# A change to a kernel

A Trainium2 kernel in raw Bass. Each change is traced through the code before it is run; then its result is given, and at the end why.

## The inputs

The reference program's inputs, by name, type and shape:

~~~text
x: float32 [8, 100, 256]
ctx_1024: float32 [8, 361, 256]
mask_Bx1x1xS2_bk0: bool [8, 1, 1, 361]
L0_xattn_Wq: float32 [256, 256]
L0_xattn_Wk: float32 [256, 256]
L0_xattn_Wv: float32 [256, 256]
L0_xattn_Wo: float32 [256, 256]
L0_xattn_rel_bias: float32 [16, 32]
L0_ffn_w_gate: float32 [768, 256]
L0_ffn_w_up: float32 [768, 256]
L0_ffn_w_down: float32 [256, 768]
~~~

## The kernel

This version passes the check below. Parts that the changes do not touch are left out, as marked.

~~~python
from contextlib import ExitStack
import numpy as np
import concourse.bass as bass
from concourse import mybir
ALU = mybir.AluOpType
ACT = mybir.ActivationFunctionType
AX = mybir.AxisListType
F32 = mybir.dt.float32
F32R = mybir.dt.float32r
BF16 = mybir.dt.bfloat16
I16 = mybir.dt.int16
U16 = mybir.dt.uint16
U8 = mybir.dt.uint8
RMAX = bass.bass_isa.ReduceOp.max
P = 128
B, TQ, TK, DM = 8, 100, 361, 256
H, DK = 16, 16
GH = 4
NG = H // GH
NI = B * NG
NH = NI * GH
KC = DM // P
NT = 3
KT = (TK + NT - 1) // NT
TKE = TK + TK % 2
TKP = NT * KT
HW = 4 * DK
PW = 2 * (HW + DK)
NTOK = B * TQ
HALF = NTOK // 2
FF = 768
FC = FF // P
WBLK = 32
NBLK = FC * DM // WBLK
NREL = TQ + TK - 1
NBUCKET = 32
MASKED = float(2.0 ** 100)
LN_EPS = 1e-5
PRODUCTS = [(0, 0), (0, 1), (1, 0)]
ACT_QMAX = 32767.0
W_QMAX = 7.0
MIN_SCALE = 1e-12
UBITS = 65536.0
ROUND = 1.5 * 2.0 ** 23
FAR_FROM = [8, 12, 16, 23, 32, 46, 64, 91]
def bucket_of(rel):
    dist = abs(rel)
    bucket = dist if dist < 8 else 7 + sum(dist >= d for d in FAR_FROM)
    return bucket + (NBUCKET // 2 if rel > 0 else 0)
def build(nc, x, ctxT, mask, wqT, wkT, wvT, woT, relT, w_gate, w_up, w_down, onehot, hmask, ident, out):
    rel_row = nc.dram_tensor("rel_row", [H, NREL], F32, kind="Internal")
    with ExitStack() as ctx:
        def sb(name, shape, dt=F32):
            return ctx.enter_context(nc.sbuf_tensor(name, shape, dt))
        def sem(name):
            return ctx.enter_context(nc.semaphore(name))
        bank = [ctx.enter_context(nc.psum_tensor(f"bank{n}", [P, 512], F32)) for n in range(8)]
# ... lines 58 to 60 left out
        region_ffw = sb("region_ffw", [P, 3 * FC * DM])
        region_w = sb("region_w", [P, 3 * KC * DM])
# ... lines 63 to 66 left out
        x_sb = sb("x_sb", [TQ, B, DM])
# ... lines 68 to 70 left out
        ident_sb = sb("ident_sb", [P, P])
# ... lines 72 to 77 left out
        ffw = region_ffw[:].rearrange("p (m n) -> p m n", m=3)
# ... lines 79 to 81 left out
        xn = region_x[0:TQ, :].rearrange("p (b d) -> p b d", b=B)
# ... lines 83 to 93 left out
        attnT = region_xT[:].rearrange("p (s n) -> p s n", s=NI // 2)
        stats = sb("stats", [TQ, B, 6])
        mv = sb("mv", [TQ, B, 2])
        veps = sb("veps", [TQ, B])
        rstd = sb("rstd", [TQ, B])
# ... lines 99 to 102 left out
        part = sb("part", [P, 5, 2 * FC])
        amax = sb("amax", [P, 5])
        gmax = sb("gmax", [P, 5])
        scl = sb("scl", [P, 5, 4])
        unit = sb("unit", [P, 2])
        wT = region_k[:, 0:6 * FC * DM].rearrange("p (m s n) -> p m s n", m=3, s=2)
        xq = region_q[:, 0:2 * KC * NTOK].rearrange("p (s k n) -> p s k n", s=2, k=KC)
        oq = [t[:, 0:FC * NTOK].rearrange("p (k n) -> p k n", k=FC) for t in (region_q, region_k)]
        gate, up = (t[:, 0:FC * NTOK].rearrange("p (c n) -> p c n", c=FC) for t in (region_ctx, region_bias))
        g_int, u_int = (region_v[:, m * FC * NTOK // 2:(m + 1) * FC * NTOK // 2].bitcast(I16).rearrange("p (c n) -> p c n", c=FC)
                        for m in range(2))
        s_int = region_ffw[:, 0:FC * NTOK // 2].bitcast(U16).rearrange("p (c n) -> p c n", c=FC)
        x_int = region_ffw[:, FC * NTOK // 2:(FC + KC) * NTOK // 2].bitcast(I16).rearrange("p (c n) -> p c n", c=KC)
# ... lines 116 to 118 left out
        dve_step, pool_step = sem("dve_step"), sem("pool_step")
        ln_var, ln_rstd, xn_done = sem("ln_var"), sem("ln_rstd"), sem("xn_done")
# ... lines 121 to 126 left out
        pt_ready = sem("pt_ready")
        o_ready, rsum_done, attn_done = sem("o_ready"), sem("rsum_done"), sem("attn_done")
        tail_pe, tail_act, tail_dve = sem("tail_pe"), sem("tail_act"), sem("tail_dve")
        amax_ready, gmax_ready, scale_ready = sem("amax_ready"), sem("gmax_ready"), sem("scale_ready")
        sig_ready, sint_ready = sem("sig_ready"), sem("sint_ready")
        XT_BEFORE, Q_BEFORE = 3, 4
        def of_batch(b):
            return [("k", b, m) for m in range(KC)] + [("v", b, t) for t in range(NT)]
# ... lines 135 to 141 left out
        def on_dve(n):
            return jobs[n][0] in ("q", "k")
        def dve_after(n):
            return sum(on_dve(m) for m in range(n + 1))
# ... lines 146 to 155 left out
        P_WO, P_XT, P_GU = 9 + B // 2, 9 + B, 9 + B + 4 * FC
        A_GU = 9 + B // 2
        T_RES = 9 + B // 2
        T_XT = T_RES + 1
        T_O = T_XT + 1
        T_OUT = T_O
        FILLS = 7
        SCALES_AFTER, ROUND_AFTER = (2, 3, 4), (4, 5, 6)
        block = ctx.enter_context(nc.Block())
        @block.sync
        def _(sp):
            sp.dma_start(onehot_sb[:], onehot).then_inc(loaded["const"], 16)
            sp.dma_start(rel_sb[:], relT).then_inc(loaded["const"], 16)
            sp.dma_start(wk_sb, wkT.rearrange("(c p) m -> p c m", p=P)).then_inc(loaded["wk"], 16)
            for b in range(B):
                sp.dma_start(ctxT_sb[:, b], ctxT[:, b]).then_inc(ctx_loaded[b], 16)
            sp.wait_ge(act_evac, first_job["rel"] + 1)
            sp.dma_start(rel_row.ap(), relrow_sb[:]).then_inc(relrow_stored, 16)
            sp.wait_ge(relrow_stored, 16)
            window = bass.AP(rel_row, 0, [[1, TQ], [NREL, H], [1, TK]])
            sp.dma_start(bias_sb[:], window).then_inc(bias_loaded, 16)
            for c in range(B // 2):
                sp.wait_ge(tail_dve, T_OUT + c + 1)
                sp.dma_start(out[:, 2 * c:2 * c + 2, :], x_sb[:, 2 * c:2 * c + 2, :]).then_inc(out_stored, 16)
            sp.wait_ge(out_stored, 16 * (B // 2))
        @block.gpsimd
        def _(pool):
            steps = [0]
            def link(ins):
                steps[0] += 1
                ins.then_inc(pool_step, 1)
                pool.wait_ge(pool_step, steps[0])
            pool.dma_start(mask_u8, mask.rearrange("b n -> (b n)").partition_broadcast(TQ)).then_inc(loaded["mask"], 16)
            nc.gpsimd.memset(mhalf[:], -0.5).then_inc(fill_done, 1)
            nc.gpsimd.memset(kst[:, :, TK:].bitcast(F32), 0.0).then_inc(fill_done, 1)
            nc.gpsimd.memset(amax[:], 0.0).then_inc(fill_done, 1)
            def rsqrt_of_var(n):
                pool.wait_ge(ln_var, n)
                link(nc.gpsimd.tensor_scalar(veps[:], mv[:, :, 1], LN_EPS, None, ALU.add))
                nc.gpsimd.tensor_tensor(rstd[:], veps[:], mhalf[:], ALU.pow).then_inc(ln_rstd, 1)
            rsqrt_of_var(1)
            pool.wait_ge(loaded["mask"], 16)
            nc.gpsimd.tensor_scalar(mask_add[:].rearrange("p b n -> p (b n)"), mask_u8, -1.0, MASKED,
                                    ALU.add, ALU.mult).then_inc(mask_done, 1)
            def prepare(b, g, i):
                u = g % 2
                pool.wait_ge(loaded["const"], 64)
                if not (isinstance(i, int) and i < 2):
                    pool.wait_ge(scores_ready, i * GH - GH)
                nc.gpsimd.tensor_tensor(
                    qm[:, u, 0], qh[:, bass.ds(i, 1), :].bitcast(F32).to_broadcast([P, GH, TQ]),
                    hmask_sb[:].unsqueeze(2).to_broadcast([P, GH, TQ]), ALU.mult).then_inc(qm_high, 1)
                pool.wait_ge(mask_done, 1)
                if not (isinstance(i, int) and i < 2):
                    pool.wait_ge(z_done, i * GH - GH)
                nc.gpsimd.tensor_tensor(
                    mbias[:, u], bias_sb[:, g * GH:(g + 1) * GH, :],
                    mask_add[:, bass.ds(b, 1), :].to_broadcast([TQ, GH, TK]), ALU.add).then_inc(bias_ready, 1)
            def blocks(m):
                return ffw[:, m, :].rearrange("p (n k) -> p n k", k=WBLK)
            for m in range(3):
                pool.wait_ge(winv_done, m + 1)
                nc.gpsimd.tensor_tensor(blocks(m), blocks(m), winv[:, m, :].unsqueeze(2).to_broadcast([P, NBLK, WBLK]),
                                        ALU.mult).then_inc(wdiv_done, 1)
            for m in range(3):
                pool.wait_ge(wround_done, m + 1)
                nc.gpsimd.tensor_tensor(blocks(m), blocks(m), wscale[:, m, :].unsqueeze(2).to_broadcast([P, NBLK, WBLK]),
                                        ALU.mult).then_inc(ffw_done, 1)
            pool.wait_ge(job_done, last_job["xT"] + 1)
            pairs = v_st[:].rearrange("p u t a w -> p (u t a) w")
            for at, n, value in ((0, 2 * DK, 0.0), (2 * DK, DK, 1.0), (3 * DK, HW, 0.0), (HW + 3 * DK, DK, 1.0)):
                nc.gpsimd.memset(pairs[:, :, at:at + n], value).then_inc(fill_done, 1)
            pool.wait_ge(act_evac, last_job["q"] + 1)
            pool.wait_ge(dve_evac, dve_after(last_job["q"]))
            pool.wait_ge(bias_loaded, 16)
            pool.wait_ge(job_done, half_used)
            for g in range(NG):
                prepare(0, g, g)
            with nc.gpsimd.Fori(1, B) as b:
                for g in range(NG):
                    prepare(b, g, b * NG + g)
            rsqrt_of_var(2)
            for n in range(5):
                pool.wait_ge(amax_ready, n + 1)
                nc.gpsimd.partition_all_reduce(gmax[:, n:n + 1], amax[:, n:n + 1], P, RMAX).then_inc(gmax_ready, 1)
        @block.tensor
        def _(pe):
# ... lines 243 to 291 left out
            def weigh(p, j):
                i = p * 2 + j // GH
                u, pair, second = j // GH, j % GH // 2, j % 2
                o = bank[6 + u][pair * HW:(pair + 1) * HW, 0:TQ]
                pe.wait_ge(pt_ready, p * 8 + j + 1)
                if j % GH == 0:
                    pe.wait_ge(v_ready, i + 1)
                    if not (isinstance(i, int) and i < 2):
                        pe.wait_ge(attn_done, i - 1)
                for t in range(NT):
                    mm = nc.tensor.matmul(o, v_st[:, u, t, pair, second * HW:(second + 1) * HW],
                                          pT[:, j % 4, t * TQ:(t + 1) * TQ],
                                          start=(not second and t == 0), stop=(bool(second) and t == NT - 1))
                mm.then_inc(o_ready, 1)
            def two_steps(p, last):
                static = isinstance(p, int)
                for j in range(8):
                    if not (last and j + 3 >= 8):
                        m = p * 8 + (j + 3)
                        jj = (j + 3) % 8
                        scores(None, jj, m, p * 2 + (j + 3) // GH, static and m < 4)
                    n = p * 8 + j
                    bk = bank[4 + j % 2]
                    pe.wait_ge(prob_ready, n + 1)
                    if not (static and n < 2):
                        pe.wait_ge(pt_ready, n - 1)
                    for t in range(NT):
                        mm = nc.tensor.transpose(bk[0:KT, t * TQ:(t + 1) * TQ], prob[:, j % 4, t * KT:(t + 1) * KT],
                                                 ident_sb[0:TQ, 0:TQ])
                    mm.then_inc(t_ready, 1)
                    if j > 0:
                        weigh(p, j - 1)
                    elif not (static and p == 0):
                        weigh(p - 1, 7)
# ... lines 326 to 334 left out
            pe.wait_ge(ffw_done, 3)
            pe.wait_ge(z_done, NH)
            pe.wait_ge(pt_ready, NH)
            pe.wait_ge(attn_done, NI)
            for r in range(9):
                m, c = r // 3, r % 3
                if r >= 8:
                    pe.wait_ge(tail_dve, r - 7)
                for j in range(4):
                    t = 4 * c + j
                    at = (t % FC) * DM + (t // FC) * P if m < 2 else (t % KC) * FF + (t // KC) * P
                    mm = nc.tensor.transpose(bank[r % 8][:, j * P:(j + 1) * P], ffw[:, m, at:at + P], ident_sb[:])
                mm.then_inc(tail_pe, 1)
            pe.wait_ge(loaded["wo"], 16)
            pe.wait_ge(tail_dve, 9)
            for c in range(B // 2):
                for j in range(2):
                    for k in range(KC):
                        mm = nc.tensor.matmul(bank[4 + c][0:TQ, j * DM:(j + 1) * DM], attnT[:, (2 * c + j) * KC + k, :],
                                              wo_sb[:, k, :], start=(k == 0), stop=(k == KC - 1))
                mm.then_inc(tail_pe, 1)
            for c in range(B // 2):
                pe.wait_ge(xn_done, B // 2 + c + 1)
# ... lines 358 to 361 left out
                mm.then_inc(tail_pe, 1)
            pe.wait_ge(tail_dve, T_XT)
            for r in range(4 * FC):
                m, fc, hf = r // (2 * FC), r // 2 % FC, r % 2
                pe.wait_ge(tail_act, A_GU + max(r - 7, 0))
# ... lines 367 to 371 left out
                mm.then_inc(tail_pe, 1)
            pe.wait_ge(tail_act, A_GU + 4 * FC)
            for c in range(B // 2):
                pe.wait_ge(tail_dve, T_O)
                for j in range(2):
                    for k in range(FC):
                        for ws, xs in PRODUCTS:
                            mm = nc.tensor.matmul(bank[c][0:TQ, j * DM:(j + 1) * DM], oq[xs][:, k, (2 * c + j) * TQ:(2 * c + j + 1) * TQ],
                                                  wT[:, 2, ws, k * DM:(k + 1) * DM], start=(k == 0 and (ws, xs) == PRODUCTS[0]),
                                                  stop=(k == FC - 1 and (ws, xs) == PRODUCTS[-1]))
                mm.then_inc(tail_pe, 1)
        @block.scalar
        def _(act):
            act.dma_start(x_sb[:], x).then_inc(loaded["x"], 16)
            act.dma_start(ident_sb[:], ident).then_inc(loaded["const"], 16)
            act.dma_start(hmask_sb[:], hmask).then_inc(loaded["const"], 16)
            act.dma_start(wv_sb[:], wvT.rearrange("(c p) m -> p c m", p=P)).then_inc(loaded["wv"], 16)
            act.dma_start(wq_sb, wqT.rearrange("(c p) g m -> p c g m", p=P)).then_inc(loaded["wq"], 16)
            act.dma_start(ffw[:, 0, :].rearrange("p (c i) -> p c i", c=FC),
                          w_gate.rearrange("(c p) i -> p c i", p=P)).then_inc(loaded["ffw"], 16)
# ... lines 392 to 426 left out
            def two_steps(p, last):
                for j in range(8):
                    n = p * 8 + j
                    if not (last and j == 7):
                        exponent(p, (j + 1) % 8, n + 1)
                    act.wait_ge(t_ready, n + 1)
                    if not (isinstance(n, int) and n < 4):
                        act.wait_ge(o_ready, n - 3)
                    nc.scalar.copy(pT[:, j % 4, :], bank[4 + j % 2][0:KT, 0:NT * TQ]).then_inc(pt_ready, 1)
                    if j == 1:
                        stage_values(p * 2 + 1, 1)
                    if j == 5 and not last:
                        stage_values(p * 2 + 2, 0)
            act.wait_ge(fill_done, FILLS)
            act.wait_ge(act_evac, len(jobs))
            stage_values(0, 0)
            exponent(0, 0, 0)
# ... lines 444 to 447 left out
            for r in range(9):
                act.wait_ge(tail_pe, r + 1)
                nc.scalar.copy(wT[:, r // 3, 0, r % 3 * 512:(r % 3 + 1) * 512], bank[r % 8][:]).then_inc(tail_act, 1)
            act.wait_ge(tail_pe, P_XT)
            act.wait_ge(scale_ready, 1)
            for c in range(B // 2):
                nc.scalar.activation(x_int[:, :, 2 * c * TQ:2 * (c + 1) * TQ],
                                     bank[c][:, 0:4 * TQ].rearrange("p (k n) -> p k n", k=KC),
                                     ACT.Copy, scale=scl[:, 0, 2:3]).then_inc(tail_act, 1)
            def gate_up(r):
                m, fc, hf = r // (2 * FC), r // 2 % FC, r % 2
                act.wait_ge(tail_pe, P_XT + r + 1)
                nc.scalar.copy((gate, up)[m][:, fc, hf * HALF:(hf + 1) * HALF], bank[r % 8][:, 0:HALF]).then_inc(tail_act, 1)
            for r in range(4 * FC):
                gate_up(r)
            act.wait_ge(scale_ready, 2)
            for fc in range(FC):
                act.wait_ge(sint_ready, fc + 1)
                nc.scalar.activation(gate[:, fc, :], g_int[:, fc, :], ACT.Sigmoid,
                                     scale=scl[:, 1, 1:2]).then_inc(sig_ready, 1)
        @block.vector
        def _(dve):
            steps = [0]
            def link(ins):
                steps[0] += 1
                ins.then_inc(dve_step, 1)
                dve.wait_ge(dve_step, steps[0])
            def variance(rep):
                for b in range(B):
                    if rep:
                        if b % 2 == 0:
                            dve.wait_ge(tail_pe, 9 + b // 2 + 1)
                            link(nc.vector.tensor_tensor(x_sb[:, b:b + 2, :], bank[4 + b // 2][0:TQ, :].rearrange("p (j d) -> p j d", j=2),
                                                         x_sb[:, b:b + 2, :], ALU.add))
                            dve.sem_inc(tail_dve, 1)
                    ins = nc.vector.bn_stats(stats[:, b, :], x_sb[:, b, :])
                link(ins)
                for b in range(B):
                    ins = nc.vector.bn_aggr(mv[:, b, :], stats[:, b, :])
                ins.then_inc(ln_var, 1)
            def normalize_tokens(rep):
                dve.wait_ge(ln_rstd, rep + 1)
                for b in range(B):
                    ins = nc.vector.tensor_scalar(xn[:, b, :], x_sb[:, b, :], mv[:, b, 0:1], rstd[:, b:b + 1],
                                                  ALU.subtract, ALU.mult)
                    if b % 2 == 1:
                        ins.then_inc(xn_done, 1)
            def weight_scales(m):
                link(nc.vector.tensor_reduce(wmax[:, m, :], ffw[:, m, :].rearrange("p (n k) -> p n k", k=WBLK), AX.X, ALU.max,
                                             apply_absolute_value=True))
                link(nc.vector.tensor_scalar(wscale[:, m, :], wmax[:, m, :], 1.0 / W_QMAX, MIN_SCALE, ALU.mult, ALU.max))
                nc.vector.reciprocal(winv[:, m, :], wscale[:, m, :]).then_inc(winv_done, 1)
            def round_weights(m):
                dve.wait_ge(wdiv_done, m + 1)
                link(nc.vector.tensor_scalar(ffw[:, m, :], ffw[:, m, :], ROUND, -ROUND, ALU.add, ALU.add))
                nc.vector.tensor_scalar(ffw[:, m, :], ffw[:, m, :], W_QMAX, -W_QMAX - 1.0, ALU.min, ALU.max).then_inc(wround_done, 1)
            dve.wait_ge(loaded["x"], 16)
            variance(0)
            for n, (kind, a, c) in enumerate(jobs):
                if not on_dve(n):
                    continue
                bk = bank[n % 8]
                dve.wait_ge(act_evac, n + 1)
                if kind == "q":
                    part_of = [t[:].rearrange("p (b g) q -> p b g q", g=NG)[:, c * B // 2:(c + 1) * B // 2, a, :] for t in (qh, ql)]
# ... lines 513 to 520 left out
                if (kind, c) == ("k", KC - 1):
                    if a == 0:
                        normalize_tokens(0)
                    if a in SCALES_AFTER:
                        dve.wait_ge(loaded["ffw"], 48)
                        weight_scales(SCALES_AFTER.index(a))
                    if a in ROUND_AFTER:
# ... lines 528 to 547 left out
            def normalize(i, u, s):
                dve.wait_ge(o_ready, i * GH + GH)
                o = bank[6 + u]
                nc.vector.reciprocal(rsum[:, u, :], o[:, 0:TQ]).then_inc(rsum_done, 1)
                dve.wait_ge(rsum_done, i + 1)
                for pair in range(2):
                    values, sums = pair * HW, pair * HW + 2 * DK
                    rows = (2 * u + pair) * 2 * DK
                    ins = nc.vector.tensor_tensor(
                        attnT[rows:rows + 2 * DK, bass.ds(s, 1), :].rearrange("p a n -> p (a n)"), o[values:values + 2 * DK, 0:TQ],
                        rsum[sums:sums + 2 * DK, u, :], ALU.mult)
                ins.then_inc(attn_done, 1)
            def two_steps(p, last):
                for j in range(8):
                    if not (last and j + 2 >= 8):
                        biased((j + 2) % 8, p * 8 + j + 2, p * 2 + (j + 2) // GH)
                    if j == 1 and not (isinstance(p, int) and p == 0):
                        normalize(p * 2 - 1, 1, p - 1)
                    if j == 5:
                        normalize(p * 2, 0, p)
                    if j % GH == 2 and not last:
                        mask_low(p * 2 + 2 + j // GH, j // GH)
# ... lines 570 to 581 left out
            for r in range(9):
                dve.wait_ge(tail_act, r + 1)
                wcols = slice(r % 3 * 512, (r % 3 + 1) * 512)
                nc.vector.tensor_tensor(wT[:, r // 3, 1, wcols], bank[r % 8][:], wT[:, r // 3, 0, wcols].bitcast(F32),
                                        ALU.subtract).then_inc(tail_dve, 1)
            variance(1)
            normalize_tokens(1)
            def scale_of(n, s_in):
                t, s, inv, f = (scl[:, n, c:c + 1] for c in range(4))
                dve.wait_ge(gmax_ready, n + 1)
                if s_in is None:
                    link(nc.vector.tensor_scalar(s, gmax[:, n:n + 1], 1.0 / ACT_QMAX, MIN_SCALE, ALU.mult, ALU.max))
                    nc.vector.reciprocal(inv, s).then_inc(scale_ready, 1)
                    return
                link(nc.vector.tensor_scalar(t, gmax[:, n:n + 1], s_in, 1.0 / ACT_QMAX, ALU.mult, ALU.mult))
                link(nc.vector.tensor_scalar(s, t, MIN_SCALE, None, ALU.max))
                link(nc.vector.reciprocal(inv, s))
                link(nc.vector.tensor_tensor(f, inv, s_in, ALU.mult))
                dve.sem_inc(scale_ready, 1)
            dve.wait_ge(xn_done, B)
            nc.vector.tensor_reduce(amax[0:TQ, 0:1], xn[:], AX.XY, ALU.max, apply_absolute_value=True).then_inc(amax_ready, 1)
            scale_of(0, None)
            dve.wait_ge(tail_act, A_GU)
            link(nc.vector.tensor_copy(xq[:, 0], x_int[:]))
            nc.vector.tensor_tensor(xq[:, 1], x_int[:], xq[:, 0].bitcast(F32), ALU.subtract).then_inc(tail_dve, 1)
            def maxima(n, m):
                for r in range(2 * FC):
                    dve.wait_ge(tail_act, A_GU + m * 2 * FC + r + 1)
                    ins = nc.vector.tensor_reduce(part[:, n, r:r + 1], (gate, up)[m][:, r // 2, r % 2 * HALF:(r % 2 + 1) * HALF],
                                                  AX.X, ALU.max, apply_absolute_value=True)
                link(ins)
                nc.vector.tensor_reduce(amax[:, n:n + 1], part[:, n, 0:2 * FC], AX.X, ALU.max).then_inc(amax_ready, 1)
            maxima(1, 0)
            scale_of(1, scl[:, 0, 1:2])
            for fc in range(FC):
                nc.vector.tensor_scalar(g_int[:, fc, :], gate[:, fc, :], scl[:, 1, 3:4], None, ALU.mult).then_inc(sint_ready, 1)
            maxima(2, 1)
            scale_of(2, scl[:, 0, 1:2])
            for fc in range(FC):
                nc.vector.tensor_scalar(u_int[:, fc, :], up[:, fc, :], scl[:, 2, 3:4], None, ALU.mult)
            for fc in range(FC):
                dve.wait_ge(sig_ready, fc + 1)
                link(nc.vector.tensor_scalar(s_int[:, fc, :], gate[:, fc, :], UBITS, None, ALU.mult))
                link(nc.vector.tensor_tensor(gate[:, fc, :], g_int[:, fc, :], s_int[:, fc, :], ALU.mult))
                ins = nc.vector.tensor_reduce(part[:, 3, fc:fc + 1], gate[:, fc, :], AX.X, ALU.max, apply_absolute_value=True)
            link(ins)
            nc.vector.tensor_reduce(amax[:, 3:4], part[:, 3, 0:FC], AX.X, ALU.max).then_inc(amax_ready, 1)
            unit = scl[:, 0, 3:4]
            link(nc.vector.tensor_scalar(unit, scl[:, 1, 1:2], 1.0 / UBITS, None, ALU.mult))
            scale_of(3, unit)
            for fc in range(FC):
                link(nc.vector.tensor_scalar(g_int[:, fc, :], gate[:, fc, :], scl[:, 3, 3:4], None, ALU.mult))
                link(nc.vector.tensor_tensor(up[:, fc, :], g_int[:, fc, :], u_int[:, fc, :], ALU.mult))
                ins = nc.vector.tensor_reduce(part[:, 4, fc:fc + 1], up[:, fc, :], AX.X, ALU.max, apply_absolute_value=True)
            link(ins)
            nc.vector.tensor_reduce(amax[:, 4:5], part[:, 4, 0:FC], AX.X, ALU.max).then_inc(amax_ready, 1)
            unit = scl[:, 0, 0:1]
            link(nc.vector.tensor_tensor(unit, scl[:, 3, 1:2], scl[:, 2, 1:2], ALU.mult))
            scale_of(4, unit)
            for fc in range(FC):
                link(nc.vector.tensor_scalar(g_int[:, fc, :], up[:, fc, :], scl[:, 4, 3:4], None, ALU.mult))
                link(nc.vector.tensor_copy(oq[0][:, fc, :], g_int[:, fc, :]))
                ins = nc.vector.tensor_tensor(oq[1][:, fc, :], g_int[:, fc, :], oq[0][:, fc, :].bitcast(F32), ALU.subtract)
            ins.then_inc(tail_dve, 1)
            for c in range(B // 2):
                dve.wait_ge(tail_pe, P_GU + c + 1)
                nc.vector.scalar_tensor_tensor(
                    out=x_sb[:, 2 * c:2 * c + 2, :].rearrange("p j d -> p (j d)"), in0=bank[c][0:TQ, :],
                    scalar=scl[0:TQ, 4, 1:2], in1=x_sb[:, 2 * c:2 * c + 2, :].rearrange("p j d -> p (j d)"),
                    op0=ALU.mult, op1=ALU.add).then_inc(tail_dve, 1)
def kernel(x, ctx_1024, mask_Bx1x1xS2_bk0, L0_xattn_Wq, L0_xattn_Wk, L0_xattn_Wv, L0_xattn_Wo, L0_xattn_rel_bias,
# ... lines 653 to 680 left out
    for name, a in layout.items():
        a = np.ascontiguousarray(a)
        arrays[f"in_{name}"] = a
        args.append(nc.dram_tensor(f"in_{name}", a.shape, mybir.dt.from_np(a.dtype), kind="ExternalInput").ap())
    out = nc.dram_tensor("out_y", (TQ, B, DM), F32, kind="ExternalOutput").ap()
# ... lines 686 to 689 left out
~~~

## The check

Each version is built for the chip and then run in the instruction-level simulator with its race detector on. The run must end, and the outputs must be finite and agree with the reference within bounds. A version can fail by a data race, a semaphore race, a deadlock, NaN or inf, wrong values, a read of memory that it has not written, or a refusal by the build. The simulator fills memory that was never written with NaN and refuses most reads of bytes that still belong to an earlier tile.

## Change 1, to the kernel above

~~~diff
--- before.py
+++ after.py
@@ -112,7 +112,7 @@
         g_int, u_int = (region_v[:, m * FC * NTOK // 2:(m + 1) * FC * NTOK // 2].bitcast(I16).rearrange("p (c n) -> p c n", c=FC)
                         for m in range(2))
         s_int = region_ffw[:, 0:FC * NTOK // 2].bitcast(U16).rearrange("p (c n) -> p c n", c=FC)
-        x_int = region_ffw[:, FC * NTOK // 2:(FC + KC) * NTOK // 2].bitcast(I16).rearrange("p (c n) -> p c n", c=KC)
+        x_int = region_w[:, 0:KC * NTOK // 2].bitcast(I16).rearrange("p (c n) -> p c n", c=KC)
         loaded = {n: sem(f"loaded_{n}") for n in ("x", "wq", "wk", "wv", "wo", "const", "mask", "ffw")}
         ctx_loaded = [sem(f"ctx_loaded{b}") for b in range(B)]
         relrow_stored, bias_loaded, out_stored = sem("relrow_stored"), sem("bias_loaded"), sem("out_stored")
@@ -126,9 +126,16 @@
         scores_ready, z_done, prob_ready, t_ready = sem("scores_ready"), sem("z_done"), sem("prob_ready"), sem("t_ready")
         pt_ready = sem("pt_ready")
         o_ready, rsum_done, attn_done = sem("o_ready"), sem("rsum_done"), sem("attn_done")
-        tail_pe, tail_act, tail_dve = sem("tail_pe"), sem("tail_act"), sem("tail_dve")
+        wo_made, res_done = sem("wo_made"), sem("res_done")
+        w_turned, w_high, w_low = sem("w_turned"), sem("w_high"), sem("w_low")
+        x_turned, xint_act, xint_dve = sem("x_turned"), sem("xint_act"), sem("xint_dve")
+        x_high, x_low = sem("x_high"), sem("x_low")
         amax_ready, gmax_ready, scale_ready = sem("amax_ready"), sem("gmax_ready"), sem("scale_ready")
-        sig_ready, sint_ready = sem("sig_ready"), sem("sint_ready")
+        gu_made, gu_copied, gint_done = sem("gu_made"), sem("gu_copied"), sem("gint_done")
+        sig_done, sint_done, h_done = sem("sig_done"), sem("sint_done"), sem("h_done")
+        uint_done, hint_done, o_done = sem("uint_done"), sem("hint_done"), sem("o_done")
+        oint_done, o_high, o_low = sem("oint_done"), sem("o_high"), sem("o_low")
+        down_made, y_done = sem("down_made"), sem("y_done")
         XT_BEFORE, Q_BEFORE = 3, 4
         def of_batch(b):
             return [("k", b, m) for m in range(KC)] + [("v", b, t) for t in range(NT)]
@@ -153,12 +160,11 @@
             first_job.setdefault(kind, n)
             last_job[kind] = n
         half_used = jobs.index(("v", 3, NT - 1)) + 1
-        P_WO, P_XT, P_GU = 9 + B // 2, 9 + B, 9 + B + 4 * FC
-        A_GU = 9 + B // 2
-        T_RES = 9 + B // 2
-        T_XT = T_RES + 1
-        T_O = T_XT + 1
-        T_OUT = T_O
+        WGROUPS = 9
+        W_GATE, W_UP = 3, 6
+        GROUPS = 4 * FC
+        def group(r):
+            return r // (2 * FC), r // FC % 2, r % FC
         FILLS = 7
         SCALES_AFTER, ROUND_AFTER = (2, 3, 4), (4, 5, 6)
         block = ctx.enter_context(nc.Block())
@@ -175,9 +181,13 @@
             window = bass.AP(rel_row, 0, [[1, TQ], [NREL, H], [1, TK]])
             sp.dma_start(bias_sb[:], window).then_inc(bias_loaded, 16)
             for c in range(B // 2):
-                sp.wait_ge(tail_dve, T_OUT + c + 1)
+                sp.wait_ge(y_done, 2 * c + 2)
                 sp.dma_start(out[:, 2 * c:2 * c + 2, :], x_sb[:, 2 * c:2 * c + 2, :]).then_inc(out_stored, 16)
             sp.wait_ge(out_stored, 16 * (B // 2))
+        def turned(c):
+            return bank[c][:, 0:4 * TQ].rearrange("p (k n) -> p k n", k=KC)
+        def of_tokens(t, c):
+            return t[:, :, 2 * c * TQ:2 * (c + 1) * TQ]
         @block.gpsimd
         def _(pool):
             steps = [0]
@@ -235,9 +245,11 @@
                 for g in range(NG):
                     prepare(b, g, b * NG + g)
             rsqrt_of_var(2)
-            for n in range(5):
+            def over_partitions(n):
                 pool.wait_ge(amax_ready, n + 1)
                 nc.gpsimd.partition_all_reduce(gmax[:, n:n + 1], amax[:, n:n + 1], P, RMAX).then_inc(gmax_ready, 1)
+            for n in range(5):
+                over_partitions(n)
         @block.tensor
         def _(pe):
             pe.wait_ge(loaded["const"], 64)
@@ -332,54 +344,74 @@
                 two_steps(p, False)
             two_steps(NI // 2 - 1, True)
             weigh(NI // 2 - 1, 7)
+            def turn_weights(r):
+                m, c = r // 3, r % 3
+                bk = bank[4 + r % 4]
+                if r >= 4:
+                    pe.wait_ge(w_low, r - 3)
+                for j in range(4):
+                    n = 4 * c + j
+                    at = (n % FC) * DM + (n // FC) * P if m < 2 else (n % KC) * FF + (n // KC) * P
+                    mm = nc.tensor.transpose(bk[:, j * P:(j + 1) * P], ffw[:, m, at:at + P], ident_sb[:])
+                mm.then_inc(w_turned, 1)
             pe.wait_ge(ffw_done, 3)
+            pe.wait_ge(pt_ready, NH)
             pe.wait_ge(z_done, NH)
-            pe.wait_ge(pt_ready, NH)
-            pe.wait_ge(attn_done, NI)
-            for r in range(9):
-                m, c = r // 3, r % 3
-                if r >= 8:
-                    pe.wait_ge(tail_dve, r - 7)
-                for j in range(4):
-                    t = 4 * c + j
-                    at = (t % FC) * DM + (t // FC) * P if m < 2 else (t % KC) * FF + (t // KC) * P
-                    mm = nc.tensor.transpose(bank[r % 8][:, j * P:(j + 1) * P], ffw[:, m, at:at + P], ident_sb[:])
-                mm.then_inc(tail_pe, 1)
+            turn_weights(0)
+            turn_weights(1)
             pe.wait_ge(loaded["wo"], 16)
-            pe.wait_ge(tail_dve, 9)
             for c in range(B // 2):
+                pe.wait_ge(attn_done, 2 * NG * (c + 1))
                 for j in range(2):
                     for k in range(KC):
-                        mm = nc.tensor.matmul(bank[4 + c][0:TQ, j * DM:(j + 1) * DM], attnT[:, (2 * c + j) * KC + k, :],
+                        mm = nc.tensor.matmul(bank[c][0:TQ, j * DM:(j + 1) * DM], attnT[:, (2 * c + j) * KC + k, :],
                                               wo_sb[:, k, :], start=(k == 0), stop=(k == KC - 1))
-                mm.then_inc(tail_pe, 1)
+                mm.then_inc(wo_made, 1)
+            for r in range(2, 6):
+                turn_weights(r)
             for c in range(B // 2):
+                pe.wait_ge(res_done, c + 1)
                 pe.wait_ge(xn_done, B // 2 + c + 1)
                 for j in range(2):
                     for k in range(KC):
                         mm = nc.tensor.transpose(bank[c][:, (2 * k + j) * TQ:(2 * k + j + 1) * TQ],
                                                  xn[:, 2 * c + j, k * P:(k + 1) * P], ident_sb[0:TQ, 0:TQ])
-                mm.then_inc(tail_pe, 1)
-            pe.wait_ge(tail_dve, T_XT)
-            for r in range(4 * FC):
-                m, fc, hf = r // (2 * FC), r // 2 % FC, r % 2
-                pe.wait_ge(tail_act, A_GU + max(r - 7, 0))
+                mm.then_inc(x_turned, 1)
+            for r in range(6, WGROUPS):
+                turn_weights(r)
+            pe.wait_ge(w_low, W_GATE)
+            for r in range(GROUPS):
+                m, hf, fc = group(r)
+                if fc == 0 and m == 0:
+                    pe.wait_ge(x_low, B // 4 * (hf + 1))
+                if r == 4:
+                    pe.wait_ge(w_low, WGROUPS)
+                if r >= 8:
+                    pe.wait_ge(gu_copied, r - 7)
                 for k in range(KC):
                     for ws, xs in PRODUCTS:
                         mm = nc.tensor.matmul(bank[r % 8][:, 0:HALF], wT[:, m, ws, k * FF + fc * P:k * FF + (fc + 1) * P],
                                               xq[:, xs, k, hf * HALF:(hf + 1) * HALF], start=(k == 0 and (ws, xs) == PRODUCTS[0]),
                                               stop=(k == KC - 1 and (ws, xs) == PRODUCTS[-1]))
-                mm.then_inc(tail_pe, 1)
-            pe.wait_ge(tail_act, A_GU + 4 * FC)
-            for c in range(B // 2):
-                pe.wait_ge(tail_dve, T_O)
-                for j in range(2):
-                    for k in range(FC):
-                        for ws, xs in PRODUCTS:
-                            mm = nc.tensor.matmul(bank[c][0:TQ, j * DM:(j + 1) * DM], oq[xs][:, k, (2 * c + j) * TQ:(2 * c + j + 1) * TQ],
-                                                  wT[:, 2, ws, k * DM:(k + 1) * DM], start=(k == 0 and (ws, xs) == PRODUCTS[0]),
-                                                  stop=(k == FC - 1 and (ws, xs) == PRODUCTS[-1]))
-                mm.then_inc(tail_pe, 1)
+                mm.then_inc(gu_made, 1)
+            def down(b, k, ws, xs):
+                first, final = (k == 0 and (ws, xs) == PRODUCTS[0]), (k == FC - 1 and (ws, xs) == (0, 1))
+                return nc.tensor.matmul(bank[b][0:TQ, 0:DM], oq[xs][:, k, b * TQ:(b + 1) * TQ],
+                                        wT[:, 2, ws, k * DM:(k + 1) * DM], start=first, stop=final)
+            pe.wait_ge(gu_copied, GROUPS)
+            for k in range(FC - 1):
+                pe.wait_ge(o_high, k + 1)
+                for b in range(B):
+                    down(b, k, 0, 0)
+                    down(b, k, 1, 0)
+                pe.wait_ge(o_low, k + 1)
+                for b in range(B):
+                    down(b, k, 0, 1)
+            pe.wait_ge(o_low, FC)
+            for b in range(B):
+                down(b, FC - 1, 0, 0)
+                down(b, FC - 1, 1, 0)
+                down(b, FC - 1, 0, 1).then_inc(down_made, 1)
         @block.scalar
         def _(act):
             act.dma_start(x_sb[:], x).then_inc(loaded["x"], 16)
@@ -445,26 +477,45 @@
             with nc.scalar.Fori(1, NI // 2 - 1) as p:
                 two_steps(p, False)
             two_steps(NI // 2 - 1, True)
-            for r in range(9):
-                act.wait_ge(tail_pe, r + 1)
-                nc.scalar.copy(wT[:, r // 3, 0, r % 3 * 512:(r % 3 + 1) * 512], bank[r % 8][:]).then_inc(tail_act, 1)
-            act.wait_ge(tail_pe, P_XT)
+            def weights_high(r):
+                act.wait_ge(w_turned, r + 1)
+                nc.scalar.copy(wT[:, r // 3, 0, r % 3 * 512:(r % 3 + 1) * 512], bank[4 + r % 4][:]).then_inc(w_high, 1)
+            for r in range(6):
+                weights_high(r)
             act.wait_ge(scale_ready, 1)
+            for c in range(B // 4):
+                act.wait_ge(x_turned, c + 1)
+                nc.scalar.activation(of_tokens(x_int, c), turned(c), ACT.Copy, scale=scl[:, 0, 2:3]).then_inc(xint_act, 1)
             for c in range(B // 2):
-                nc.scalar.activation(x_int[:, :, 2 * c * TQ:2 * (c + 1) * TQ],
-                                     bank[c][:, 0:4 * TQ].rearrange("p (k n) -> p k n", k=KC),
-                                     ACT.Copy, scale=scl[:, 0, 2:3]).then_inc(tail_act, 1)
-            def gate_up(r):
-                m, fc, hf = r // (2 * FC), r // 2 % FC, r % 2
-                act.wait_ge(tail_pe, P_XT + r + 1)
-                nc.scalar.copy((gate, up)[m][:, fc, hf * HALF:(hf + 1) * HALF], bank[r % 8][:, 0:HALF]).then_inc(tail_act, 1)
-            for r in range(4 * FC):
-                gate_up(r)
+                if c < B // 4:
+                    act.wait_ge(xint_act, c + 1)
+                else:
+                    act.wait_ge(xint_dve, c - B // 4 + 1)
+                nc.scalar.copy(of_tokens(xq[:, 0], c), of_tokens(x_int, c)).then_inc(x_high, 1)
+            for r in range(6, WGROUPS):
+                weights_high(r)
+            def copy_group(r):
+                m, hf, fc = group(r)
+                act.wait_ge(gu_made, r + 1)
+                nc.scalar.copy((gate, up)[m][:, fc, hf * HALF:(hf + 1) * HALF], bank[r % 8][:, 0:HALF]).then_inc(gu_copied, 1)
+            for r in range(2 * FC + 2):
+                copy_group(r)
             act.wait_ge(scale_ready, 2)
             for fc in range(FC):
-                act.wait_ge(sint_ready, fc + 1)
-                nc.scalar.activation(gate[:, fc, :], g_int[:, fc, :], ACT.Sigmoid,
-                                     scale=scl[:, 1, 1:2]).then_inc(sig_ready, 1)
+                act.wait_ge(gint_done, fc + 1)
+                nc.scalar.activation(gate[:, fc, :], g_int[:, fc, :], ACT.Sigmoid, scale=scl[:, 1, 1:2]).then_inc(sig_done, 1)
+                if fc < FC - 1:
+                    copy_group(2 * FC + 2 + 2 * fc)
+                act.wait_ge(sig_done, fc + 1)
+                nc.scalar.activation(s_int[:, fc, :], gate[:, fc, :], ACT.Copy, scale=UBITS).then_inc(sint_done, 1)
+                if fc < FC - 1:
+                    copy_group(2 * FC + 3 + 2 * fc)
+            act.wait_ge(scale_ready, 3)
+            for fc in range(FC):
+                nc.scalar.activation(u_int[:, fc, :], up[:, fc, :], ACT.Copy, scale=scl[:, 2, 3:4]).then_inc(uint_done, 1)
+                if fc > 0:
+                    act.wait_ge(scale_ready, 4)
+                    nc.scalar.activation(g_int[:, fc, :], gate[:, fc, :], ACT.Copy, scale=scl[:, 3, 3:4]).then_inc(hint_done, 1)
         @block.vector
         def _(dve):
             steps = [0]
@@ -472,26 +523,15 @@
                 steps[0] += 1
                 ins.then_inc(dve_step, 1)
                 dve.wait_ge(dve_step, steps[0])
-            def variance(rep):
-                for b in range(B):
-                    if rep:
-                        if b % 2 == 0:
-                            dve.wait_ge(tail_pe, 9 + b // 2 + 1)
-                            link(nc.vector.tensor_tensor(x_sb[:, b:b + 2, :], bank[4 + b // 2][0:TQ, :].rearrange("p (j d) -> p j d", j=2),
-                                                         x_sb[:, b:b + 2, :], ALU.add))
-                            dve.sem_inc(tail_dve, 1)
-                    ins = nc.vector.bn_stats(stats[:, b, :], x_sb[:, b, :])
-                link(ins)
+            def variance():
                 for b in range(B):
                     ins = nc.vector.bn_aggr(mv[:, b, :], stats[:, b, :])
                 ins.then_inc(ln_var, 1)
-            def normalize_tokens(rep):
-                dve.wait_ge(ln_rstd, rep + 1)
-                for b in range(B):
-                    ins = nc.vector.tensor_scalar(xn[:, b, :], x_sb[:, b, :], mv[:, b, 0:1], rstd[:, b:b + 1],
-                                                  ALU.subtract, ALU.mult)
-                    if b % 2 == 1:
-                        ins.then_inc(xn_done, 1)
+            def normalize_tokens(b):
+                ins = nc.vector.tensor_scalar(xn[:, b, :], x_sb[:, b, :], mv[:, b, 0:1], rstd[:, b:b + 1],
+                                              ALU.subtract, ALU.mult)
+                if b % 2 == 1:
+                    ins.then_inc(xn_done, 1)
             def weight_scales(m):
                 link(nc.vector.tensor_reduce(wmax[:, m, :], ffw[:, m, :].rearrange("p (n k) -> p n k", k=WBLK), AX.X, ALU.max,
                                              apply_absolute_value=True))
@@ -502,7 +542,10 @@
                 link(nc.vector.tensor_scalar(ffw[:, m, :], ffw[:, m, :], ROUND, -ROUND, ALU.add, ALU.add))
                 nc.vector.tensor_scalar(ffw[:, m, :], ffw[:, m, :], W_QMAX, -W_QMAX - 1.0, ALU.min, ALU.max).then_inc(wround_done, 1)
             dve.wait_ge(loaded["x"], 16)
-            variance(0)
+            for b in range(B):
+                ins = nc.vector.bn_stats(stats[:, b, :], x_sb[:, b, :])
+            link(ins)
+            variance()
             for n, (kind, a, c) in enumerate(jobs):
                 if not on_dve(n):
                     continue
@@ -520,7 +563,9 @@
                 ins.then_inc(dve_evac, 1)
                 if (kind, c) == ("k", KC - 1):
                     if a == 0:
-                        normalize_tokens(0)
+                        dve.wait_ge(ln_rstd, 1)
+                        for b in range(B):
+                            normalize_tokens(b)
                     if a in SCALES_AFTER:
                         dve.wait_ge(loaded["ffw"], 48)
                         weight_scales(SCALES_AFTER.index(a))
@@ -579,13 +624,37 @@
                 two_steps(p, False)
             two_steps(NI // 2 - 1, True)
             normalize(NI - 1, 1, NI // 2 - 1)
-            for r in range(9):
-                dve.wait_ge(tail_act, r + 1)
+            def weights_low(r):
+                dve.wait_ge(w_high, r + 1)
                 wcols = slice(r % 3 * 512, (r % 3 + 1) * 512)
-                nc.vector.tensor_tensor(wT[:, r // 3, 1, wcols], bank[r % 8][:], wT[:, r // 3, 0, wcols].bitcast(F32),
-                                        ALU.subtract).then_inc(tail_dve, 1)
-            variance(1)
-            normalize_tokens(1)
+                nc.vector.tensor_tensor(wT[:, r // 3, 1, wcols], bank[4 + r % 4][:], wT[:, r // 3, 0, wcols].bitcast(F32),
+                                        ALU.subtract).then_inc(w_low, 1)
+            weights_low(0)
+            weights_low(1)
+            for c in range(B // 2):
+                dve.wait_ge(wo_made, c + 1)
+                pair = x_sb[:, 2 * c:2 * c + 2, :]
+                nc.vector.tensor_tensor(pair, bank[c][0:TQ, :].rearrange("p (j d) -> p j d", j=2), pair,
+                                        ALU.add).then_inc(res_done, 1)
+                dve.wait_ge(res_done, c + 1)
+                for b in (2 * c, 2 * c + 1):
+                    ins = nc.vector.bn_stats(stats[:, b, :], x_sb[:, b, :])
+            link(ins)
+            variance()
+            weights_low(2)
+            weights_low(3)
+            dve.wait_ge(ln_rstd, 2)
+            for c in range(B // 2 + 1):
+                if c < B // 2:
+                    normalize_tokens(2 * c)
+                    normalize_tokens(2 * c + 1)
+                if c > 0:
+                    dve.wait_ge(xn_done, B // 2 + c)
+                    ins = nc.vector.tensor_reduce(part[0:TQ, 0, c - 1:c], xn[:, 2 * c - 2:2 * c, :], AX.XY, ALU.max,
+                                                  apply_absolute_value=True)
+            link(ins)
+            nc.vector.tensor_reduce(amax[0:TQ, 0:1], part[0:TQ, 0, 0:B // 2], AX.X, ALU.max).then_inc(amax_ready, 1)
+            weights_low(4)
             def scale_of(n, s_in):
                 t, s, inv, f = (scl[:, n, c:c + 1] for c in range(4))
                 dve.wait_ge(gmax_ready, n + 1)
@@ -598,57 +667,74 @@
                 link(nc.vector.reciprocal(inv, s))
                 link(nc.vector.tensor_tensor(f, inv, s_in, ALU.mult))
                 dve.sem_inc(scale_ready, 1)
-            dve.wait_ge(xn_done, B)
-            nc.vector.tensor_reduce(amax[0:TQ, 0:1], xn[:], AX.XY, ALU.max, apply_absolute_value=True).then_inc(amax_ready, 1)
             scale_of(0, None)
-            dve.wait_ge(tail_act, A_GU)
-            link(nc.vector.tensor_copy(xq[:, 0], x_int[:]))
-            nc.vector.tensor_tensor(xq[:, 1], x_int[:], xq[:, 0].bitcast(F32), ALU.subtract).then_inc(tail_dve, 1)
-            def maxima(n, m):
-                for r in range(2 * FC):
-                    dve.wait_ge(tail_act, A_GU + m * 2 * FC + r + 1)
-                    ins = nc.vector.tensor_reduce(part[:, n, r:r + 1], (gate, up)[m][:, r // 2, r % 2 * HALF:(r % 2 + 1) * HALF],
-                                                  AX.X, ALU.max, apply_absolute_value=True)
+            for c in range(B // 4, B // 2):
+                dve.wait_ge(x_turned, c + 1)
+                nc.vector.tensor_scalar(of_tokens(x_int, c), turned(c), scl[:, 0, 2:3], None, ALU.mult).then_inc(xint_dve, 1)
+            for c in range(B // 2):
+                dve.wait_ge(x_high, c + 1)
+                nc.vector.tensor_tensor(of_tokens(xq[:, 1], c), of_tokens(x_int, c), of_tokens(xq[:, 0], c).bitcast(F32),
+                                        ALU.subtract).then_inc(x_low, 1)
+            for r in range(5, WGROUPS):
+                weights_low(r)
+            def largest_of_group(r):
+                m, hf, fc = group(r)
+                dve.wait_ge(gu_copied, r + 1)
+                return nc.vector.tensor_reduce(part[:, 1 + m, hf * FC + fc:hf * FC + fc + 1],
+                                               (gate, up)[m][:, fc, hf * HALF:(hf + 1) * HALF],
+                                               AX.X, ALU.max, apply_absolute_value=True)
+            def largest(n, pieces, ins):
                 link(ins)
-                nc.vector.tensor_reduce(amax[:, n:n + 1], part[:, n, 0:2 * FC], AX.X, ALU.max).then_inc(amax_ready, 1)
-            maxima(1, 0)
+                nc.vector.tensor_reduce(amax[:, n:n + 1], part[:, n, 0:pieces], AX.X, ALU.max).then_inc(amax_ready, 1)
+            for r in range(2 * FC):
+                ins = largest_of_group(r)
+            largest(1, 2 * FC, ins)
             scale_of(1, scl[:, 0, 1:2])
             for fc in range(FC):
-                nc.vector.tensor_scalar(g_int[:, fc, :], gate[:, fc, :], scl[:, 1, 3:4], None, ALU.mult).then_inc(sint_ready, 1)
-            maxima(2, 1)
+                nc.vector.tensor_scalar(g_int[:, fc, :], gate[:, fc, :], scl[:, 1, 3:4], None, ALU.mult).then_inc(gint_done, 1)
+            link(nc.vector.tensor_scalar(unit[:, 0:1], scl[:, 1, 1:2], 1.0 / UBITS, None, ALU.mult))
+            largest_of_group(2 * FC)
+            ins = largest_of_group(2 * FC + 1)
+            for fc in range(FC + 1):
+                if fc < FC:
+                    dve.wait_ge(sint_done, fc + 1)
+                    nc.vector.tensor_tensor(gate[:, fc, :], g_int[:, fc, :], s_int[:, fc, :], ALU.mult).then_inc(h_done, 1)
+                if fc < FC - 1:
+                    largest_of_group(2 * FC + 2 + 2 * fc)
+                    ins = largest_of_group(2 * FC + 3 + 2 * fc)
+                elif fc == FC - 1:
+                    largest(2, 2 * FC, ins)
+                if fc > 0:
+                    dve.wait_ge(h_done, fc)
+                    gated_max = nc.vector.tensor_reduce(part[:, 3, fc - 1:fc], gate[:, fc - 1, :], AX.X, ALU.max,
+                                                        apply_absolute_value=True)
+            largest(3, FC, gated_max)
             scale_of(2, scl[:, 0, 1:2])
+            scale_of(3, unit[:, 0:1])
+            link(nc.vector.tensor_scalar(g_int[:, 0, :], gate[:, 0, :], scl[:, 3, 3:4], None, ALU.mult))
+            for fc in range(FC + 1):
+                if fc < FC:
+                    dve.wait_ge(uint_done, fc + 1)
+                    if fc > 0:
+                        dve.wait_ge(hint_done, fc)
+                    nc.vector.tensor_tensor(up[:, fc, :], g_int[:, fc, :], u_int[:, fc, :], ALU.mult).then_inc(o_done, 1)
+                if fc > 0:
+                    dve.wait_ge(o_done, fc)
+                    ins = nc.vector.tensor_reduce(part[:, 4, fc - 1:fc], up[:, fc - 1, :], AX.X, ALU.max,
+                                                  apply_absolute_value=True)
+            link(nc.vector.tensor_tensor(unit[:, 1:2], scl[:, 3, 1:2], scl[:, 2, 1:2], ALU.mult))
+            largest(4, FC, ins)
+            scale_of(4, unit[:, 1:2])
             for fc in range(FC):
-                nc.vector.tensor_scalar(u_int[:, fc, :], up[:, fc, :], scl[:, 2, 3:4], None, ALU.mult)
-            for fc in range(FC):
-                dve.wait_ge(sig_ready, fc + 1)
-                link(nc.vector.tensor_scalar(s_int[:, fc, :], gate[:, fc, :], UBITS, None, ALU.mult))
-                link(nc.vector.tensor_tensor(gate[:, fc, :], g_int[:, fc, :], s_int[:, fc, :], ALU.mult))
-                ins = nc.vector.tensor_reduce(part[:, 3, fc:fc + 1], gate[:, fc, :], AX.X, ALU.max, apply_absolute_value=True)
-            link(ins)
-            nc.vector.tensor_reduce(amax[:, 3:4], part[:, 3, 0:FC], AX.X, ALU.max).then_inc(amax_ready, 1)
-            unit = scl[:, 0, 3:4]
-            link(nc.vector.tensor_scalar(unit, scl[:, 1, 1:2], 1.0 / UBITS, None, ALU.mult))
-            scale_of(3, unit)
-            for fc in range(FC):
-                link(nc.vector.tensor_scalar(g_int[:, fc, :], gate[:, fc, :], scl[:, 3, 3:4], None, ALU.mult))
-                link(nc.vector.tensor_tensor(up[:, fc, :], g_int[:, fc, :], u_int[:, fc, :], ALU.mult))
-                ins = nc.vector.tensor_reduce(part[:, 4, fc:fc + 1], up[:, fc, :], AX.X, ALU.max, apply_absolute_value=True)
-            link(ins)
-            nc.vector.tensor_reduce(amax[:, 4:5], part[:, 4, 0:FC], AX.X, ALU.max).then_inc(amax_ready, 1)
-            unit = scl[:, 0, 0:1]
-            link(nc.vector.tensor_tensor(unit, scl[:, 3, 1:2], scl[:, 2, 1:2], ALU.mult))
-            scale_of(4, unit)
-            for fc in range(FC):
-                link(nc.vector.tensor_scalar(g_int[:, fc, :], up[:, fc, :], scl[:, 4, 3:4], None, ALU.mult))
-                link(nc.vector.tensor_copy(oq[0][:, fc, :], g_int[:, fc, :]))
-                ins = nc.vector.tensor_tensor(oq[1][:, fc, :], g_int[:, fc, :], oq[0][:, fc, :].bitcast(F32), ALU.subtract)
-            ins.then_inc(tail_dve, 1)
-            for c in range(B // 2):
-                dve.wait_ge(tail_pe, P_GU + c + 1)
-                nc.vector.scalar_tensor_tensor(
-                    out=x_sb[:, 2 * c:2 * c + 2, :].rearrange("p j d -> p (j d)"), in0=bank[c][0:TQ, :],
-                    scalar=scl[0:TQ, 4, 1:2], in1=x_sb[:, 2 * c:2 * c + 2, :].rearrange("p j d -> p (j d)"),
-                    op0=ALU.mult, op1=ALU.add).then_inc(tail_dve, 1)
+                nc.vector.tensor_scalar(g_int[:, fc, :], up[:, fc, :], scl[:, 4, 3:4], None, ALU.mult).then_inc(oint_done, 1)
+                dve.wait_ge(oint_done, fc + 1)
+                nc.vector.tensor_copy(oq[0][:, fc, :], g_int[:, fc, :]).then_inc(o_high, 1)
+                dve.wait_ge(o_high, fc + 1)
+                nc.vector.tensor_tensor(oq[1][:, fc, :], g_int[:, fc, :], oq[0][:, fc, :].bitcast(F32), ALU.subtract).then_inc(o_low, 1)
+            for b in range(B):
+                dve.wait_ge(down_made, b + 1)
+                nc.vector.scalar_tensor_tensor(out=x_sb[:, b, :], in0=bank[b][0:TQ, 0:DM], scalar=scl[0:TQ, 4, 1:2],
+                                               in1=x_sb[:, b, :], op0=ALU.mult, op1=ALU.add).then_inc(y_done, 1)
 def kernel(x, ctx_1024, mask_Bx1x1xS2_bk0, L0_xattn_Wq, L0_xattn_Wk, L0_xattn_Wv, L0_xattn_Wo, L0_xattn_rel_bias,
            L0_ffn_w_gate, L0_ffn_w_up, L0_ffn_w_down):
     import concourse.bacc as bacc
~~~

### Trace

1. The diff, hunk by hunk.
 - `x_int` moves from `region_ffw` words 2400..3200 to `region_w` words 0..800.
 - The three tail semaphores become one semaphore per stage (`w_turned`, `w_high`, `w_low`, `x_turned`, `xint_act`, `xint_dve`, `x_high`, `x_low`, `gu_made` and others).
 - `group(r)` becomes half-major.
 - Stores to `out` wait on `y_done`.
 - Helpers `turned` and `of_tokens` are added, and the Pool loop is wrapped in a function.
 - PE: weight transposes rotate over banks 4..7 and interleave with the wo matmuls (banks 0..3) and x transposes. Down uses one bank per batch.
 - ACT: it takes x_int for c=0,1, `xq[:, 0]`, `s_int`, `u_int` and most of the h integers.
 - DVE: residual, statistics and maxima are pipelined. DVE makes x_int for c=2,3, `xq[:, 1]` and the rest, and uses `unit` [P,2].

2. Spaces. `region_w` has 3*2*256 = 1536 words and x_int takes 800, giving 1600 int16 = 2*800. The aliases of `region_w` are in lines left out. x_int is written only after `scale_ready` 1, which needs the xn maxima, then `res_done` 4, then `wo_made` 4. All projection and wo matmuls are finished by then. `s_int` takes words 0..2400 of `region_ffw`. ACT writes it after `weights_high(8)`, which waited for `w_turned` 9, so ffw has been read out.

3. Removed wait: `attn_done` NI before the weight transposes. Groups 0 and 1 write banks 4 and 5, last read by the pT copies, and `pt_ready` NH covers those. Banks 6 and 7 are first taken by r=2,3, after the wo loop waited for `2 * NG * (c + 1)` = 32 = NI at c=3. For c=0 the value 8 covers i=0..7, hence s=0..3, which is what attnT slots 0..3 need. Banks 0..3 are guarded by `z_done` NH, with the scores body left out; `pt_ready` NH also follows every exponent. Nothing open there.

4. Weight rotation. r=4 reuses bank 4 and waits for `w_low` 1; r=5 waits for 2; r=8 waits for 5. DVE issues lows 0,1, then the residual, lows 2,3, and low 4 before `scale_of(0, None)`. ACT does highs 0..5, and r=5 needs `w_turned` 6, which needs only `w_low` 2. PE reaches r=6..8 after the x transposes with `w_low` 3, 4, 5 available. ACT highs 6..8 follow x_high, and DVE lows 5..8 follow x_low. No cycle.

5. Layer norm. `res_done` is waited before bn_stats reads x_sb. The last bn_stats is linked, bn_aggr raises `ln_var`, Pool answers with `ln_rstd` 2, and DVE waits for it. The maxima wait for `xn_done` 4+c, so c=1 waits for 5 and c=4 for 8. Each same-engine read of a fresh result has its wait.

6. The scalar of x_int. `scale_of(0, None)` ends with
 `link(nc.vector.tensor_scalar(s, ...))`
 `nc.vector.reciprocal(inv, s).then_inc(scale_ready, 1)` and `return`.
 The reciprocal is incremented but not linked. `inv` is `scl[:, 0, 2:3]`. The next DVE code is
 `for c in range(B // 4, B // 2): dve.wait_ge(x_turned, c + 1)` and
 `nc.vector.tensor_scalar(of_tokens(x_int, c), turned(c), scl[:, 0, 2:3], None, ALU.mult)`.
 Does any wait between them depend on the reciprocal? The first trip is c=2, waiting for `x_turned` 3. PE raises that after its transpose for c=2, whose own waits are `res_done` 3 and `xn_done` 7. Both come from DVE work before the reciprocal, and neither needs `scale_ready`. The wait can be met long before the reciprocal has issued.

7. Is same-engine order enough? The Trainium skill's VectorE page says it is not: the drain between two DVE instructions does not make a read-after-write safe, and a [P,1] result used as the next op's per-partition scalar is read stale without a semaphore. This is that case: a [P,1] reciprocal read as a pointer scalar by the next DVE instruction. In the old code the only consumer of `inv` was ACT, behind `scale_ready` 1, and DVE then waited for ACT. The change creates a DVE consumer and brings no `dve.wait_ge(scale_ready, 1)`. The other `scale_of` branch links the reciprocal and the factor, so scales 1..4 are ordered. The second trip, c=3, has one instruction between but likewise no wait.

8. x conversion otherwise. ACT x_int c=0,1 waits for `scale_ready` 1 and `x_turned`. x_high c=2,3 waits for `xint_dve` 1, 2, and x_low waits for `x_high`. Gate group r=0 waits for `x_low` 2 and r=6 for 4. Banks 2,3 were read by DVE before its first x_low, and VectorE is strict FIFO. Banks 4..7 wait at r=4 for `w_low` 9.

9. Gate/up. r=8 waits for `gu_copied` 1 and r=23 for 16. ACT copies 0..13 first, then 14+2fc and 15+2fc for fc=0..4, ending at 23. DVE takes the maxima of 12,13 and then the same pairs. ACT sigmoid waits for `gint_done`, s_int waits for `sig_done`, and h waits for `sint_done`. Counts agree.

10. Late links. In `largest(2, ...)`, `ins` is group 23's reduce, issued one trip earlier, and no `dve_step` increment lies between, so the count holds. In `largest(4, FC, ins)` the reduce precedes the `unit[:, 1:2]` product but is linked after it. In machine order the reduce increments first, so the wait meant for the product can be met by the reduce. The next wait asks for one more and covers both, before either result is read. The increments come from one FIFO engine, so this is weak as a fault.

11. Output part. u_int waits for `scale_ready` 3, the h integers for 4, and DVE's products for `uint_done` and `hint_done`. `oq[1]` covers `region_k` words 0..4800, while the down weights start at 6144. All gate/up matmuls are done by then. Down starts each bank at k=0 with (0,0) and ends at k=5 with (0,1), after `gu_copied` 24. `y_done` 2c+2 fits the stores. `unit` is no longer rebound in the vector function.

12. Weighing. Steps 6 and 7 give an unordered read-after-write on `scl[:, 0, 2:3]`, present on every schedule since no chain can supply the order. The weak point of step 10 comes later and does no harm. The race detector should name the access pair. The forecast is a data race at DVE's first x_int conversion, c=2.

Verdict before the run: it fails with a data race (chance of passing: 6 in 100).

### Result

The version failed with a data race.

~~~text
RaceCondition: Single-core race (core 0)
READ(scl) without proper synchronization with prior op WRITE(scl) which is DVE instruction #600, but this READ is only synchronized with DVE instructions through #599.
Prior Instruction I-2091 : DVE Reciprocal wait:S[dve_step]>=13 out=[dt.float32@scl_set+2:[[20, 128], [1, 1]]] in=[dt.float32@scl_set+1:[[20, 128], [1, 1]]]  update:S[scale_ready]++1
Current Instruction I-2093 : DVE TensorScalarPtr wait:S[x_turned]>=3 out=[dt.int16@region_w_set+400:[[3072, 128], [800, 2], [1, 200]]] in=[dt.float32@bank2_set:[[512, 128], [1, 400]], dt.float32@scl_set+2:[[20, 128], [1, 1]]] op0=AluOpType.mult reverse0=False op1=AluOpType.bypass reverse1=False apply_transpose=False is_tensor_scalar_addr=False is_scalar_tensor_tensor=False is_tensor_tensor_scan=False negate_second_output=False  update:S[xint_dve]++1
~~~

## Trying a fix

Steps 6 and 7 found it: the writer is the Reciprocal into `scl+2`, `inv` of `scale_of(0, None)`, which raises only `scale_ready`; the reader is the c=2 TensorScalarPtr, which waits only for `x_turned` 3. The repair tried here makes DVE wait for `scale_ready` 1.

~~~diff
--- before.py
+++ after.py
@@ -669,4 +669,5 @@
                 dve.sem_inc(scale_ready, 1)
             scale_of(0, None)
+            dve.wait_ge(scale_ready, 1)
             for c in range(B // 4, B // 2):
                 dve.wait_ge(x_turned, c + 1)
~~~

The wait counts the reciprocal's own increment, so both x_int conversions on DVE read a finished scalar. It cannot deadlock, because the reciprocal was issued before it and needs nothing later. Later increments of `scale_ready` come after the wait on the same engine, so the count holds. The other scales are linked before their use. What remains is a fault that the first one hid, such as the late link in `largest(4, FC, ins)` or a left-out alias. Chance of passing: 88 in 100.

The patched version passed the check.

The run confirms that the added wait removes the reported race and that no second fault showed; nothing was run on a chip. The patch cures the fault: DVE now waits on the reciprocal's own increment before either of its x_int conversions. It takes back none of the change. The same wait just before the `return` in the `s_in is None` branch would do equally well.

## Why change 1 failed

The deciding rule is on the Trainium skill's VectorE page: the drain does not make a same-engine read-after-write safe. It measured a [P,1] `tensor_reduce` result read stale as the next op's scalar when no semaphore stood between. Before the change only ACT read this column, behind `scale_ready` 1. `x_turned` 3 is likely met already by then, so a chip can meet the stale read too.

The trace in hindsight. The forecast was right, and steps 6 and 7 decided it. One sentence of step 2 is false: "x_int is written only after `scale_ready` 1" holds for ACT's share (c=0,1), but in the failing version nothing makes DVE's writes for c=2,3 wait for it, as steps 6 and 7 themselves show. The reuse of `region_w` stands all the same, since DVE reaches those writes only after `gmax_ready` 1, which follows the xn maxima. Step 3 leaned partly on the scores body, which is left out, and step 2 on aliases of `region_w` left out. Step 10's order of increments in `largest(4, FC, ins)` is still in the patched version, which passed. It is safe: the product's increment, which the first wait may not count, is ordered after the reduce's increment, which it does count, and the next wait covers both.

To carry over. When a change moves a consumer of a result onto the engine that produces it, check that a wait on this engine, before the consumer, depends on the producer's completion; a wait on another engine's progress orders it only if that progress depends on the producer.
